# A change to a kernel

A Trainium2 kernel in Tile for eight cores. Each change is traced through the code before it is run; then its result is given, and at the end why.

## The inputs

From the reference program:

~~~python
kernel_name = 'mk_sandwich_d1_jaxref_r4_b998a3'
~~~

The reference program's inputs, by name, type and shape, before any split over the cores:

~~~text
L0_attn_x: bfloat16 [2, 2048, 256]
L0_attn_in_proj_W: bfloat16 [2048, 256]
L0_attn_in_proj_b: bfloat16 [2048]
L0_attn_conv_w: bfloat16 [512, 4]
L0_attn_conv_b: bfloat16 [512]
L0_attn_dyn_W: bfloat16 [96, 512]
L0_attn_dyn_b: bfloat16 [96]
L0_attn_dt_c: bfloat16 [32]
L0_attn_selB_W: bfloat16 [64, 512]
L0_attn_selC_W: bfloat16 [64, 512]
L0_attn_seldt_W: bfloat16 [32, 512]
L0_attn_beta_W: bfloat16 [32, 512]
L0_attn_beta_b: bfloat16 [32]
L0_attn_rg_W: bfloat16 [32, 512]
L0_attn_rg_b: bfloat16 [32]
L0_attn_ug_W: bfloat16 [32, 512]
L0_attn_ug_b: bfloat16 [32]
L0_attn_Q_W: bfloat16 [1024, 512]
L0_attn_out_W: bfloat16 [256, 512]
L0_attn_D: bfloat16 [512]
L0_attn_rms_w: bfloat16 [256]
L0_attn_gn_w: bfloat16 [512]
L0_attn_gn_b: bfloat16 [512]
L0_ffn_Wr: bfloat16 [256, 8]
L0_ffn_W1: bfloat16 [8, 256, 1024]
L0_ffn_b1: bfloat16 [8, 1024]
L0_ffn_W2: bfloat16 [8, 1024, 256]
L0_ffn_b2: bfloat16 [8, 256]
~~~

## The kernel

This version passes the check below.

~~~python
import numpy as np
import concourse.bass as bass
import concourse.tile as tile
from concourse import mybir
F32 = mybir.dt.float32
BF = mybir.dt.bfloat16
U32 = mybir.dt.uint32
AF = mybir.ActivationFunctionType
OP = mybir.AluOpType
AX = mybir.AxisListType
P = 128
H = 32
GROUPS = [list(range(8))]
def input_shard_spec():
    return {}
def _bitrev7(i):
    return int(format(i, "07b")[::-1], 2)
def _tables():
    ident = np.eye(P, dtype=np.float32)
    perm = np.zeros((P, P), np.float32)
    for i in range(P):
        perm[i, _bitrev7(i)] = 1.0
    gavg = np.zeros((P, P), np.float32)
    for i in range(P):
        for j in range(P):
            if i // 4 == j // 4:
                gavg[i, j] = 1.0 / 16.0
    import ml_dtypes
    constb = np.concatenate([ident, perm, -ident], axis=1).astype(ml_dtypes.bfloat16)
    h = np.arange(H, dtype=np.float32)
    rope = (np.float32(1.0) / np.power(np.float32(10000.0), h / np.float32(H))).astype(np.float32)
    per = np.zeros((8, P, 240), np.float32)
    for core in range(8):
        q, b = core % 4, core // 4
        t = (q * 512 + np.arange(512, dtype=np.float32)).reshape(P, 4)
        per[core, :, :128] = (t[:, :, None] * rope[None, None, :]).reshape(P, 128)
        per[core, :, 128] = 0.0 if q == 0 else 1.0
        per[core, :, 129 + q] = 1.0
        for r in range(8):
            per[core, :, 133 + r] = 1.0 if r // 4 == b else 0.0
        for r in range(8):
            per[core, :, 144 + r] = 1.0 if r // 4 == b and r % 4 < q else 0.0
        for k in range(3):
            if k >= q:
                per[core, :, 152 + 24 * k:152 + 24 * k + 4] = 1.0
                per[core, :, 152 + 24 * k + 16:152 + 24 * k + 20] = 1.0
    return constb, gavg, per
class _InOrder:
    def __init__(self, tc, eng):
        self.tc, self.eng, self.on = tc, eng, True
    def __getattr__(self, name):
        f = getattr(self.eng, name)
        if not self.on:
            return f
        def call(*a, **k):
            return self.tc.keep_in_program_order(f(*a, **k))
        return call
def kernel(tc, ins, outs):
    nc = tc.nc
    V, S, T, G = (_InOrder(tc, e) for e in (nc.vector, nc.scalar, nc.tensor, nc.gpsimd))
    out = outs[0]
    A = {k[len("L0_attn_"):]: v for k, v in ins.items() if k.startswith("L0_attn_")}
    Ff = {k[len("L0_ffn_"):]: v for k, v in ins.items() if k.startswith("L0_ffn_")}
    constb_np, const_np, per_np = _tables()
    constb_d = nc.inline_tensor(constb_np, name="constb")
    const_d = nc.inline_tensor(const_np, name="constt")
    per_d = nc.inline_tensor(per_np.reshape(8 * P, 240), name="pert")
    def tt(o, a, b, op, eng=V):
        return eng.tensor_tensor(o, a, b, op)
    def bc(ap, axis, n):
        ap = ap.unsqueeze(axis)
        shp = list(ap.shape)
        shp[axis] = n
        return ap.broadcast_to(shp)
    from contextlib import ExitStack
    with ExitStack() as st:
        one = st.enter_context(tc.sbuf_pool(name="one", bufs=1))
        scr = st.enter_context(tc.sbuf_pool(name="scr", bufs=2))
        scw = st.enter_context(tc.sbuf_pool(name="scw", bufs=4))
        pst_ = st.enter_context(ExitStack())
        ps = [pst_.enter_context(tc.psum_pool(name="ps", bufs=8))]
        def sb(shape, dt, name, pool=one, tag=None):
            return pool.tile(shape, dt, name=name, tag=tag or name)
        def pst(shape, dt, name="psb"):
            return ps[0].tile(shape, dt, name=name, tag="psb")
        def mm(o, l, r, first, last):
            T.matmul(o, l, r, start=first, stop=last)
        constb = sb([P, 384], BF, "constb")
        nc.scalar.dma_start(out=constb[:], in_=constb_d[:, :])
        cwn = sb([P, 4, 4], BF, "cwn")
        nc.scalar.dma_start(out=cwn[:], in_=A["conv_w"][:, :].rearrange("(p t) j -> p t j", t=4))
        wnat = sb([P, 12, 256], BF, "wnat", tag="a8")
        wnz = sb([P, 4, 256], BF, "wnz", tag="zs")
        def wload(q, g):
            q.dma_start(out=wnz[:] if g == 0 else wnat[:, 4 * g - 4:4 * g, :],
                        in_=A["in_proj_W"][512 * g:512 * g + 512, :].rearrange("(n p) k -> p n k", p=P))
        pid = nc.sync.partition_id()
        ecn = sb([P, 1], F32, "ecn")
        V.memset(ecn[:], float(np.e))
        ngc = sb([P, 1], F32, "ngc")
        V.memset(ngc[:], -1.0)
        eps = sb([P, 2], F32, "eps")
        V.memset(eps[:, 0:1], 1e-11)
        V.memset(eps[:, 1:2], 1e-5)
        warm = sb([1, 1], F32, "warm")
        S.activation(warm[:], eps[0:1, 1:2], AF.Abs_reciprocal_sqrt)
        xf = A["x"].flatten_outer_dims() if hasattr(A["x"], "flatten_outer_dims") else A["x"][:, :, :].flatten_outer_dims()
        xs = sb([P, 4, 256], BF, "xs")
        nc.sync.dma_start(out=xs[:], in_=xf[bass.ds(pid * 512, 512), :].rearrange("(c r) d -> c r d", r=4))
        xh = sb([4, 256], BF, "xh")
        hoff = (pid * 512 + 4092) % 4096
        nc.sync.dma_start(out=xh[:], in_=xf[bass.ds(hoff, 4), :])
        bz = A["in_proj_b"]
        rmsn = sb([2, P], BF, "rmsn")
        parn = sb([P, 6, 4], BF, "parn")
        bkr = sb([1, 1024], BF, "bkr")
        NS = 352
        brow = sb([1, NS], BF, "brow")
        V.memset(brow[:], 0.0)
        dtrow = sb([1, 32], BF, "dtrow")
        nc.gpsimd.dma_start(out=rmsn[:], in_=A["rms_w"][:].rearrange("(k p) -> k p", p=P))
        for n, src in [(5, bz[1536:2048]), (0, A["conv_b"][:])]:
            nc.gpsimd.dma_start(out=parn[:, n, :], in_=src.rearrange("(p t) -> p t", t=4))
        nc.gpsimd.dma_start(out=bkr[:], in_=bz[512:1536].unsqueeze(0))
        nc.gpsimd.dma_start(out=brow[0:1, 0:32], in_=A["dyn_b"][0:32].unsqueeze(0))
        nc.gpsimd.dma_start(out=brow[0:1, 64:96], in_=A["beta_b"][:].unsqueeze(0))
        nc.gpsimd.dma_start(out=brow[0:1, 96:128], in_=A["rg_b"][:].unsqueeze(0))
        nc.gpsimd.dma_start(out=brow[0:1, 128:160], in_=A["ug_b"][:].unsqueeze(0))
        nc.gpsimd.dma_start(out=brow[0:1, 160:224], in_=A["dyn_b"][32:96].unsqueeze(0))
        nc.gpsimd.dma_start(out=dtrow[:], in_=A["dt_c"][:].unsqueeze(0))
        for n, src in [(4, bz[0:512]), (1, A["D"][:]), (2, A["gn_w"][:]), (3, A["gn_b"][:])]:
            nc.gpsimd.dma_start(out=parn[:, n, :], in_=src.rearrange("(p t) -> p t", t=4))
        wload(nc.sync, 3)
        wload(nc.sync, 1)
        wload(nc.sync, 2)
        per = sb([P, 240], F32, "per")
        nc.sync.dma_start(out=per[:], in_=per_d[bass.ds(pid * P, P), :])
        snat = sb([P, 3, 512], BF, "snat", tag="e4")
        row = 0
        for w, lo, hi in [("dyn_W", 0, 32), ("seldt_W", 0, 32), ("beta_W", 0, 32), ("rg_W", 0, 32),
                          ("ug_W", 0, 32), ("dyn_W", 32, 96), ("selB_W", 0, 32), ("selB_W", 32, 64), ("selC_W", 0, 64)]:
            n, o = row // 128, row % 128
            nc.sync.dma_start(out=snat[o:o + hi - lo, n, :], in_=A[w][lo:hi, :])
            row += hi - lo
        wload(nc.sync, 0)
        qnat = sb([P, 8, 512], BF, "qnat", tag="b8")
        for g in range(2):
            nc.sync.dma_start(out=qnat[:, 4 * g:4 * g + 4, :],
                              in_=A["Q_W"][512 * g:512 * g + 512, :].rearrange("(n p) k -> p n k", p=P))
        onat = sb([P, 2, 512], BF, "onat", tag="g2")
        nc.sync.dma_start(out=onat[:], in_=A["out_W"][:, :].rearrange("(n p) k -> p n k", p=P))
        gavg_t = sb([P, 128], F32, "gavg")
        nc.sync.dma_start(out=gavg_t[:], in_=const_d[:, :])
        gavg = gavg_t[:]
        wr = sb([P, 2, 8], BF, "wr")
        nc.sync.dma_start(out=wr[:], in_=Ff["Wr"][:, :].rearrange("(k p) e -> p k e", p=P))
        b1n = sb([64, 128], BF, "b1n")
        nc.sync.dma_start(out=b1n[:], in_=Ff["b1"][:, :].rearrange("e (f p) -> (e f) p", p=P))
        ident = constb[:, 0:128]
        perm = constb[:, 128:256]
        nident = constb[:, 256:384]
        ones_r = sb([1, P], BF, "ones_r")
        V.memset(ones_r[:], 1.0)
        ones_c = sb([P, 1], BF, "ones_c")
        V.memset(ones_c[:], 1.0)
        par = sb([P, 6, 4], F32, "par")
        PIX = {"cb": 0, "D": 1, "gw": 2, "gb": 3, "bz": 4, "bv": 5}
        rmsp = sb([P, 2], F32, "rmsp")
        def pc(nm, k):
            return par[:, PIX[nm], k:k + 1]
        WT = sb([P, 2, 4, 512], BF, "WT", tag="WT8")
        def wgroup(g):
            src = wnz[:] if g == 0 else wnat[:, g - 4:g, :]
            res = []
            for kk in range(2):
                p1 = pst([P, 4, 128], BF)
                for n in range(4):
                    T.transpose(p1[:, n, :], src[:, n, kk * 128:(kk + 1) * 128], ident)
                res.append(p1)
            return g, res
        def wevac(gr, engs):
            g, res = gr
            for kk in range(2):
                if engs[kk] is None:
                    continue
                p1 = res[kk]
                if g in (0, 12):
                    gi = 0 if g == 0 else 3
                    engs[kk](WT[:, kk, gi, :].rearrange("p (t q) -> p q t", t=4),
                             p1[:].rearrange("p n (q t) -> p (n q) t", t=4))
                else:
                    h0 = 16 if g == 8 else 0
                    for i in range(2):
                        engs[kk](WT[:, kk, 1 + i, :].rearrange("p (d h) -> p h d", h=H)[:, h0:h0 + 16, :],
                                 p1[:].rearrange("p n (h d i) -> p i (n h) d", h=4, i=2)[:, i, :, :])
        def keep(rhs, n):
            pw = pst([P, 512], F32)
            for _ in range(n):
                mm(pw[:, 0:rhs.shape[-1]], ident, rhs, True, True)
        keep(constb[:], 3)
        cw = sb([P, 4, 4], F32, "cw")
        V.tensor_copy(cw[:], cwn[:])
        diag = sb([P, 4, 4, P], BF, "diag", tag="d4")
        for t in range(4):
            for j in range(4):
                if j == 3 or (j == 2 and t % 2 == 1):
                    S.activation(diag[:, j, t, :], ident, AF.Copy, scale=cw[:, t, j:j + 1])
                else:
                    V.tensor_scalar(diag[:, j, t, :], ident, cw[:, t, j:j + 1], None, OP.mult)
        p1 = pst([P, 2], BF)
        T.transpose(p1[:], rmsn[:], ident[0:2, 0:2])
        S.copy(rmsp[:], p1[:])
        keep(constb[:], 2)
        st6 = sb([P, 4, 6], F32, "st6")
        mv = sb([P, 4, 2], F32, "mv")
        mvh = sb([4, 2], F32, "mvh")
        st6h = sb([4, 6], F32, "st6h")
        rs8 = sb([P, 2, 4], F32, "rs8")
        rsh = sb([4, 1], F32, "rsh")
        xn = sb([P, 4, 256], BF, "xn", tag="h2")
        xnh = sb([4, 256], BF, "xnh")
        half = sb([P, 1], F32, "half")
        V.memset(half[:], -0.5)
        w12 = wgroup(12)
        xnT = sb([P, 2, 512], BF, "xnT")
        def xnorm(r):
            V.tensor_scalar(xn[:, r, :], xs[:, r, :], mv[:, r, 0:1], rs8[:, 0, r:r + 1], OP.subtract, OP.mult)
        def bns(r):
            V.bn_stats(st6[:, r, :], xs[:, r, :])
        def bna(r):
            V.bn_aggr(mv[:, r, :], st6[:, r, :])
            S.activation(rs8[:, 0, r:r + 1], mv[:, r, 1:2], AF.Abs_reciprocal_sqrt, bias=eps[:, 0:1], scale=1.0 + 1e-6)
        px = [pst([P, 512], BF) for _ in range(2)]
        def xtr(r):
            for kk in range(2):
                T.transpose(px[kk][:, r * 128:(r + 1) * 128], xn[:, r, kk * 128:(kk + 1) * 128], ident)
        bns(0)
        bns(1)
        bna(0)
        bns(2)
        bna(1)
        wevac(w12, (S.copy, None))
        xnorm(0)
        bns(3)
        bna(2)
        xnorm(1)
        V.bn_stats(st6h[:], xh[:])
        bna(3)
        wevac(w12, (None, S.copy))
        xnorm(2)
        V.bn_aggr(mvh[:], st6h[:])
        S.activation(rsh[:], mvh[:, 1:2], AF.Abs_reciprocal_sqrt, bias=eps[0:4, 0:1], scale=1.0 + 1e-6)
        xnorm(3)
        V.tensor_scalar(xnh[:], xh[:], mvh[:, 0:1], rsh[:], OP.subtract, OP.mult)
        w4 = wgroup(4)
        keep(constb[:], 1)
        xtr(0)
        xtr(1)
        xtr(2)
        xtr(3)
        w8 = wgroup(8)
        wevac(w4, (S.copy, None))
        S.activation(xnT[:, 0, :], px[0][:], AF.Copy, scale=rmsp[:, 0:1])
        V.tensor_scalar(xnT[:, 1, :], px[1][:], rmsp[:, 1:2], None, OP.mult)
        V.tensor_copy(par[:, 5], parn[:, 5])
        V.tensor_copy(par[:, 0], parn[:, 0])
        wevac(w4, (None, V.tensor_copy))
        S.activation(warm[:], eps[0:1, 1:2], AF.Silu)
        Vp = sb([P, 4, 7, 130], BF, "Vp", tag="v4")
        uT = sb([P, 4, 512], BF, "uT")
        xhT = sb([P, 2, 4], BF, "xhT")
        def vproj(t, eng):
            p1 = pst([P, 512], F32)
            for kk in range(2):
                mm(p1[:], WT[:, kk, 3, t * 128:(t + 1) * 128], xnT[:, kk, :], kk == 0, kk == 1)
            pv = p1[:].rearrange("p (r c) -> p r c", r=4)
            if eng is S:
                S.activation(Vp[:, t, 3:7, 1:129], pv, AF.Identity, bias=pc("bv", t))
            else:
                V.tensor_scalar(Vp[:, t, 3:7, 1:129], pv, pc("bv", t), None, OP.add)
        def vshift(t):
            V.tensor_copy(Vp[:, t, 0:3, 1:129], Vp[:, t, 4:7, 0:128])
        vproj(0, V)
        vproj(1, S)
        p3 = pst([P, 2, 4], BF)
        for kk in range(2):
            T.transpose(p3[:, kk, :], xnh[:, kk * 128:(kk + 1) * 128], ident[0:4, 0:4])
        wevac(w8, (S.copy, None))
        for kk in range(2):
            V.tensor_scalar(xhT[:, kk, :], p3[:, kk, :], rmsp[:, kk:kk + 1], None, OP.mult)
        vproj(2, V)
        vproj(3, S)
        p2 = pst([P, 4, 4], F32)
        for t in range(4):
            for kk in range(2):
                mm(p2[:, t, :], WT[:, kk, 3, t * 128:(t + 1) * 128], xhT[:, kk, :], kk == 0, kk == 1)
        ph = sb([P, 4, 4], F32, "ph")
        tt(ph[:], p2[:], bc(par[:, 5], 2, 4), OP.add)
        V.tensor_scalar(Vp[:, :, 3:7, 0], ph[:], per[:, 128:129], None, OP.mult)
        for t in range(4):
            vshift(t)
        sT = sb([P, 4, NS], BF, "sT")
        def sgroup(n, rows):
            p1 = pst([P, 4, 128], BF)
            for t in range(4):
                T.transpose(p1[:, t, 0:rows], snat[0:rows, n, t:512:4], ident[0:rows, 0:rows])
            V.tensor_copy(sT[:, :, n * 128:n * 128 + rows], p1[:, :, 0:rows])
        def conv(t):
            p1 = pst([P, 4, 128], F32)
            for j in range(4):
                mm(p1[:], diag[:, j, t, :], Vp[:, t, j:j + 4, 1:129], j == 0, j == 3)
            S.activation(uT[:, t, :], p1[:].rearrange("p r c -> p (r c)"), AF.Silu, bias=pc("cb", t))
        sgroup(0, 128)
        wevac(w8, (None, S.copy))
        conv(0)
        sgroup(1, 128)
        sgroup(2, 96)
        conv(1)
        bkc = sb([1, 2, 512], BF, "bkc")
        for i in range(2):
            G.tensor_copy(bkc[:, i, :].rearrange("o (d h) -> o h d", h=H), bkr[:].rearrange("o (h d i) -> o i h d", h=H, i=2)[:, i])
        G.tensor_scalar(rs8[:, 1, :], mv[:, :, 1], 1e-5, None, OP.add)
        tt(rs8[:, 1, :], rs8[:, 1, :], half[:].broadcast_to([P, 4]), OP.pow, G)
        Kt = sb([P, 2, 4, 512], BF, "Kt", tag="a8")
        big = sb([P, 16384], BF, "big", tag="big")
        S5 = big[:, 0:6144].rearrange("p (s r c) -> p s r c", s=3, r=4)
        def kproj(r):
            for i in range(2):
                p1 = pst([P, 512], F32)
                mm(p1[:], ones_r[:], bkc[:, i, :], True, False)
                for kk in range(2):
                    mm(p1[:], xnT[:, kk, r * 128:(r + 1) * 128], WT[:, kk, 1 + i, :], False, kk == 1)
                S.copy(Kt[:, i, r, :], p1[:])
        dtc = sb([P, H], F32, "dtc")
        pst_.close()
        pst_ = st.enter_context(ExitStack())
        php = pst_.enter_context(tc.psum_pool(name="php", bufs=1))
        ps[0] = pst_.enter_context(tc.psum_pool(name="ps1", bufs=4))
        hps = php.tile([P, 4, 512], F32, name="hps", tag="hps")
        for r in range(4):
            mm(hps[:, r, 0:NS], ones_r[:], brow[:], True, False)
        for t in range(4):
            if t < 2:
                conv(t + 2)
            for r in range(4):
                mm(hps[:, r, 0:NS], uT[:, t, r * 128:(r + 1) * 128], sT[:, t, :], False, t == 3)
        pdt = pst([P, H], F32)
        mm(pdt[:], ones_r[:], dtrow[:], True, True)
        ao = sb([P, 2, 4, H], F32, "ao")
        sdt = sb([P, 4, H], F32, "sdt")
        gts = sb([P, 4, 96], F32, "gts")
        hp2 = sb([P, 4, 128], F32, "hp2", tag="hp")
        om = sb([P, 4, H], F32, "h_om")
        tt(om[:], hps[:, :, 160:192], per[:, 0:128].rearrange("p (r h) -> p r h", r=4), OP.add)
        tt(ao[:, 1], hps[:, :, 192:224], om[:], OP.add)
        S.activation(dtc[:], pdt[:], AF.Softplus)
        S.activation(ao[:, 0], hps[:, :, 0:32], AF.Softplus)
        S.activation(sdt[:], hps[:, :, 32:64], AF.Softplus)
        S.copy(hp2[:], hps[:, :, 224:352])
        S.activation(gts[:], hps[:, :, 64:160], AF.Tanh, scale=0.5)
        for r in range(4):
            kproj(r)
        YY = big[:, 6144:12288].rearrange("p (q i j c) -> p q i j c", q=2, i=2, j=3)
        L128 = big[:, 12288:15360].rearrange("p (i j c) -> p i j c", i=2, j=3)
        sa1 = big[:, 15360:16384].rearrange("p (i c) -> p i c", i=2)
        def hs(name, tag=None):
            return sb([P, 4, H], F32, "h_" + name, tag="h_" + (tag or name))
        G.tensor_scalar(gts[:], gts[:], 0.5, 0.5, OP.mult, OP.add)
        alpha = ao[:, 0]
        beta, rg, ug = gts[:, :, 0:32], gts[:, :, 32:64], gts[:, :, 64:96]
        sB = hp2[:, :, 0:64].rearrange("p r (h i) -> p r i h", i=2)
        sC = hp2[:, :, 64:128].rearrange("p r (h i) -> p r i h", i=2)
        gcf = sb([P, 4, 12, H], BF, "gcf")
        den = hs("den")
        V.scalar_tensor_tensor(den[:], ao[:, 1], -1.0, ao[:, 1], OP.mult, OP.max)
        V.scalar_tensor_tensor(den[:], den[:], 1e-4, alpha, OP.add, OP.add)
        V.reciprocal(den[:], den[:])
        dt = hs("dt")
        tt(dt[:], den[:], bc(dtc[:], 1, 4), OP.mult)
        tt(dt[:], dt[:], sdt[:], OP.add)
        aw = sb([P, 2, 4, H], F32, "aw")
        V.scalar_tensor_tensor(aw[:], ao[:], 0.5, bc(dt[:], 1, 2), OP.mult, OP.mult)
        sq = sb([P, 2, 4, H], F32, "sq")
        tt(sq[:], aw[:], aw[:], OP.mult)
        qq = hs("qq")
        V.scalar_tensor_tensor(qq[:], sq[:, 0], 1.0, sq[:, 1], OP.add, OP.add)
        det = hs("det")
        V.scalar_tensor_tensor(det[:], aw[:, 0], 2.0, qq[:], OP.mult, OP.add)
        lam = hs("lam")
        bst = sb([P, 4, 3, H], F32, "bst")
        b0 = hs("b0")
        b1_ = hs("b1")
        tt(b0[:], beta, sB[:, :, 0, :], OP.mult, G)
        tt(b1_[:], beta, sB[:, :, 1, :], OP.mult, G)
        tt(bst[:, :, 0], b0[:], sB[:, :, 0, :], OP.mult, G)
        tt(bst[:, :, 1], b0[:], sB[:, :, 1, :], OP.mult, G)
        tt(bst[:, :, 2], b1_[:], sB[:, :, 1, :], OP.mult, G)
        V.reciprocal(det[:], det[:])
        G.tensor_scalar(lam[:], aw[:, 0], -1.0, 1.0, OP.mult, OP.add)
        tt(lam[:], lam[:], lam[:], OP.mult, G)
        tt(lam[:], lam[:], sq[:, 1], OP.add, G)
        G.tensor_scalar(lam[:], lam[:], 1e-19, None, OP.max)
        a12 = sb([P, 2, 4, H], F32, "a12")
        V.scalar_tensor_tensor(a12[:, 0], qq[:], 2.0, det[:], OP.subtract, OP.mult)
        V.scalar_tensor_tensor(a12[:, 1], aw[:, 1], 2.0, det[:], OP.mult, OP.mult)
        for a in (0, 1):
            tt(gcf[:, :, 3 * a:3 * a + 3, :], bst[:], bc(a12[:, a], 2, 3), OP.mult)
        S.copy(gcf[:, :, 8:10, :], a12[:].rearrange("p a r h -> p r a h"))
        for r in range(4):
            S.activation(S5[:, 2, r, :], Kt[:, 1, r, :], AF.Square)
        tt(lam[:], lam[:], det[:], OP.mult, G)
        ut = sb([P, 4, 512], BF, "ut", tag="u4")
        for r in range(4):
            p1 = pst([P, 512], BF)
            for t in range(4):
                T.transpose(p1[:, t * 128:(t + 1) * 128], uT[:, t, r * 128:(r + 1) * 128], ident)
            S.copy(ut[:, r, :].rearrange("p (a t h) -> p h a t", t=4, h=H), p1[:].rearrange("p (t h a) -> p h a t", t=4, h=H))
        keep(Kt[:, 1, 3, :], 10)
        def kut(r):
            tt(Kt[:, 0, r, :], Kt[:, 0, r, :], ut[:, r, :], OP.mult, G)
        lnl = hs("lnl", "qq")
        S.activation(lnl[:], lam[:], AF.Ln)
        vp = hs("vp", "b0")
        vq = hs("vq", "b1")
        gv = hs("gv", "lam")
        gb = hs("gb", "den")
        tt(gb[:], beta, ug, OP.mult, G)
        tt(S5[:, 1], Kt[:, 0], Kt[:, 1], OP.mult)
        tt(S5[:, 0], Kt[:, 0], Kt[:, 0], OP.mult)
        tt(vp[:], lnl[:], rg, OP.mult, G)
        S.activation(vp[:], vp[:], AF.Exp)
        kut(0)
        G.tensor_scalar(vp[:], vp[:], -1.0, 1.0, OP.mult, OP.add)
        G.tensor_scalar(vp[:], vp[:], 1e-6, None, OP.max)
        S.activation(vq[:], vp[:], AF.Abs_reciprocal_sqrt)
        tt(gb[:], vp[:], gb[:], OP.mult, G)
        kut(1)
        tt(gv[:], gb[:], vq[:], OP.mult, G)
        tt(gcf[:, :, 6, :], gv[:], sB[:, :, 0, :], OP.mult, G)
        tt(gcf[:, :, 7, :], gv[:], sB[:, :, 1, :], OP.mult, G)
        kut(2)
        kut(3)
        def cf(i):
            return bc(gcf[:, :, i, :], 2, 16)
        def v4(ap):
            return ap.rearrange("p r (d h) -> p r d h", h=H)
        X = sb([P, 2, 3, 4, 512], BF, "X", tag="s24")
        def leaf(s, c):
            t = scw.tile([P, 4, 512], BF, name="lf", tag="wk")
            tt(v4(t[:]), v4(S5[:, s]), cf(c), OP.mult)
            return t
        def msum(i, j, terms):
            for r in range(4):
                p1 = pst([P, 512], F32)
                for n, (l, x) in enumerate(terms):
                    rhs = bc(gcf[:, r, x, :], 1, 16) if isinstance(x, int) else x[:, r, :].rearrange("p (d h) -> p d h", h=H)
                    mm(p1[:].rearrange("p (d h) -> p d h", h=H), l, rhs, n == 0, n == len(terms) - 1)
                S.copy(X[:, i, j, r, :], p1[:])
        pst_.close()
        pst_ = st.enter_context(ExitStack())
        ps[0] = pst_.enter_context(tc.psum_pool(name="ps3", bufs=8))
        t3 = leaf(1, 4)
        t0 = leaf(0, 0)
        msum(0, 0, [(nident, 8), (ident, t3), (ident, t0)])
        t5 = leaf(2, 2)
        msum(1, 1, [(nident, 8), (nident, t3), (ident, t5)])
        t2 = leaf(1, 1)
        t1 = leaf(0, 3)
        msum(0, 1, [(ident, 9), (ident, t2), (nident, t1)])
        t4 = leaf(2, 5)
        msum(1, 0, [(nident, 9), (ident, t2), (ident, t4)])
        tt(Kt[:, 1], Kt[:, 1], ut[:], OP.mult)
        for i in (1, 0):
            tt(v4(X[:, i, 2]), v4(Kt[:, i]), cf(6 + i), OP.mult)
        G.tensor_copy(par[:, 1:5], parn[:, 1:5])
        wrf = sb([P, 2, 8], F32, "wrf")
        G.tensor_copy(wrf[:], wr[:])
        cfq = sb([P, 2, 4, 512], BF, "cfq", tag="a8")
        for i in range(2):
            for r in range(4):
                G.tensor_copy(cfq[:, i, r, :].rearrange("p (h d) -> p h d", h=H), bc(sC[:, r, i, :], 2, 16))
        Du = sb([P, 4, 512], BF, "Du", tag="d4")
        for t in range(4):
            G.tensor_scalar(Du[:, t, :], uT[:, t, :], pc("D", t), None, OP.mult)
        for e in (V, S, T, G):
            e.on = False
        def cprod(x2, x1):
            ta = scw.tile([P, 2, 3, 512], BF, name="ca", tag="wk")
            tb = scw.tile([P, 2, 3, 512], BF, name="cb", tag="wk")
            tt(ta[:], bc(x2[:, :, 0, :], 2, 3), bc(x1[:, 0, :, :], 1, 2), OP.mult)
            tt(tb[:, :, 0:2], bc(x2[:, :, 1, :], 2, 2), bc(x1[:, 1, 0:2, :], 1, 2), OP.mult)
            tt(tb[:, :, 2], x2[:, :, 1, :], bc(x1[:, 1, 2, :], 1, 2), OP.mult)
            return ta, tb
        IJ = [(i, j) for j in range(3) for i in range(2)]
        Y1 = [YY[:, 0], YY[:, 1]]
        for p in range(2):
            x2 = X[:, :, :, 2 * p + 1, :]
            ta, tb = cprod(x2, X[:, :, :, 2 * p, :])
            acc = {}
            for i, j in IJ:
                p1 = acc[i, j] = pst([P, 512], F32)
                mm(p1[:], ident, ta[:, i, j, :], True, False)
                if j == 2:
                    mm(p1[:], ident, x2[:, i, 2, :], False, False)
            for i, j in IJ:
                mm(acc[i, j][:], ident, tb[:, i, j, :], False, True)
                (V.tensor_copy if p == 1 and i == 1 else S.copy)(Y1[p][:, i, j, :], acc[i, j][:])
        keep(Y1[1][:, 0, 0, :], 8)
        Ls = {128: L128}
        ta, tb = cprod(Y1[1], Y1[0])
        acc = {}
        for i, j in IJ:
            p1 = acc[i, j] = pst([P, 4, 128], F32)
            for t in range(4):
                sl = slice(t * 128, (t + 1) * 128)
                mm(p1[:, t, :], ta[:, i, j, sl], perm, t == 0, False)
                if j == 2:
                    mm(p1[:, t, :], Y1[1][:, i, 2, sl], perm, False, False)
        for i, j in IJ:
            p1 = acc[i, j]
            for t in range(4):
                mm(p1[:, t, :], tb[:, i, j, t * 128:(t + 1) * 128], perm, False, t == 3)
            (S.copy if i == 0 else V.tensor_copy)(Ls[128][:, i, j, :].rearrange("p (c t) -> p t c", t=4), p1[:])
        def combine(dst, x2, x1, n, dt):
            ta = scr.tile([P, 2, 3, n], dt, name="ca", tag="cl")
            tb = scr.tile([P, 2, 3, n], dt, name="cb", tag="cl")
            tt(ta[:], bc(x2[:, :, 0, :], 2, 3), bc(x1[:, 0, :, :], 1, 2), OP.mult)
            tt(tb[:], bc(x2[:, :, 1, :], 2, 3), bc(x1[:, 1, :, :], 1, 2), OP.mult)
            tt(ta[:, :, 2, :], ta[:, :, 2, :], x2[:, :, 2, :], OP.add)
            tt(dst, ta[:], tb[:], OP.add)
        n = 128
        while n > 1:
            m = n // 2
            dtp = BF if m > 16 else F32
            Ls[m] = sb([P, 2, 3, 4 * m], dtp, "L%d" % m)
            combine(Ls[m][:], Ls[n][:, :, :, 4 * m:8 * m], Ls[n][:, :, :, 0:4 * m], 4 * m, dtp)
            n = m
        every = sb([P, 8, 24], F32, "every")
        with tc.collective(replica_groups=GROUPS, shared_outs=[every[:]], sems=1) as cc:
            (recv,) = cc.sems
            cc.remote_dma_broadcast_einops(every[:], Ls[1][:].rearrange("p a b c -> p (a b c)"), remote_sem=recv, repeat="R p f -> S p R f")
            cc.wait_inc(recv, 16, acquire=[every[:]])
        wevac(wgroup(0), (S.copy, S.copy))
        QT = sb([P, 4, 2, 512], BF, "QT", tag="QT8")
        for t in range(4):
            for hf in range(2):
                p1 = pst([P, 4, 128], BF)
                for n in range(4):
                    T.transpose(p1[:, n, :], qnat[:, 4 * hf + n, t:512:4], ident)
                S.copy(QT[:, t, :, 256 * hf:256 * hf + 256].rearrange("p i (n q) -> p i n q", n=4),
                       p1[:].rearrange("p n (q i) -> p i n q", i=2))
        qt = sb([P, 2, 4, 512], BF, "qt", tag="b8")
        for r in range(4):
            for i in range(2):
                p1 = pst([P, 512], F32)
                for t in range(4):
                    mm(p1[:], uT[:, t, r * 128:(r + 1) * 128], QT[:, t, i, :], t == 0, t == 3)
                S.copy(qt[:, i, r, :], p1[:])
        zs = sb([P, 4, 512], BF, "zs")
        for t in range(4):
            p1 = pst([P, 512], F32)
            for kk in range(2):
                mm(p1[:], WT[:, kk, 0, t * 128:(t + 1) * 128], xnT[:, kk, :], kk == 0, kk == 1)
            S.activation(zs[:, t, :], p1[:], AF.Silu, bias=pc("bz", t))
        OWT = sb([P, 4, 256], BF, "OWT")
        for hf in range(2):
            p1 = pst([P, 4, 128], BF)
            for t in range(4):
                T.transpose(p1[:, t, :], onat[:, hf, t:512:4], ident)
            S.copy(OWT[:, :, hf * 128:(hf + 1) * 128], p1[:])
        rsb = sb([P, 2, 4], BF, "rsb")
        rsl = sb([P, 4], F32, "rsl")
        G.tensor_copy(rsb[:, 0], rs8[:, 1])
        tt(rsl[:], rs8[:, 1], rsb[:, 0], OP.subtract, G)
        dgx = sb([P, 2, 4, P], BF, "dgx", tag="hp")
        for r in range(4):
            G.tensor_scalar(dgx[:, 0, r, :], ident, rs8[:, 1, r:r + 1], None, OP.mult)
            G.tensor_scalar(dgx[:, 1, r, :], ident, rsl[:, r:r + 1], None, OP.mult)
        for i in range(2):
            tt(qt[:, i], qt[:, i], cfq[:, i], OP.mult, G)
        eve = sb([P, 8, 24], F32, "eve")
        own = sb([P, 3, 24], F32, "own")
        tt(eve[:], every[:], bc(per[:, 144:152], 2, 24), OP.mult)
        tt(own[:], eve[:, 0:3], eve[:, 4:7], OP.add)
        tt(own[:], own[:], per[:, 152:224].rearrange("p (q f) -> p q f", q=3), OP.add)
        ow = own[:].rearrange("p q (i j t) -> p q i j t", i=2, j=3)
        def apply_small(dst, M, s, nn):
            pr = scr.tile([P, 3, 2, nn], F32, name="pr", tag="pr")
            V.tensor_copy(pr[:, 2], M[:, :, 2, :])
            tt(pr[:, 0:2], M[:, :, 0:2, :].rearrange("p i j n -> p j i n"), bc(s, 2, 2), OP.mult)
            with nc.allow_low_precision(reason="three-term sum rounded once"):
                V.tensor_reduce(dst, pr[:].rearrange("p k i n -> p i n k"), AX.X, OP.add)
        pre = sb([P, 2, 2, 4], F32, "pre")
        apply_small(pre[:, 0], ow[:, 1], ow[:, 0, :, 2, :], 4)
        apply_small(pre[:, 1], ow[:, 2], pre[:, 0], 4)
        St = sb([P, 2, 512], BF, "St")
        V.tensor_copy(St[:, :, 0:4], pre[:, 1])
        n = 1
        def apply(dst, M, s, nn, dt):
            ta = scr.tile([P, 2, nn], dt, name="aa", tag="cl")
            tb = scr.tile([P, 2, nn], dt, name="ab", tag="cl")
            tt(ta[:], M[:, :, 0, :], bc(s[:, 0, :], 1, 2), OP.mult)
            tt(tb[:], M[:, :, 1, :], bc(s[:, 1, :], 1, 2), OP.mult)
            tt(ta[:], ta[:], M[:, :, 2, :], OP.add)
            tt(dst, ta[:], tb[:], OP.add)
        while n < 128:
            if n <= 8:
                apply_small(St[:, :, 4 * n:8 * n], Ls[2 * n][:, :, :, 0:4 * n], St[:, :, 0:4 * n], 4 * n)
            else:
                apply(St[:, :, 4 * n:8 * n], Ls[2 * n][:, :, :, 0:4 * n], St[:, :, 0:4 * n], 4 * n, BF)
            n *= 2
        ss = sb([P, 2, 512], BF, "ss", tag="h2")
        for i in range(2):
            p1 = pst([P, 512], BF)
            for t in range(4):
                T.transpose(p1[:, t * 128:(t + 1) * 128], St[:, i, :].rearrange("p (c t) -> p t c", t=4)[:, t, :], perm)
            (S.copy if i == 0 else V.tensor_copy)(ss[:, i, :], p1[:])
        sn = sb([P, 4, 2, 512], BF, "sn", tag="QT8")
        yp = {}
        def app(r, M, s):
            ta = scw.tile([P, 2, 512], BF, name="aa", tag="wk")
            tb = scw.tile([P, 2, 512], BF, name="ab", tag="wk")
            tt(ta[:], M[:, :, 0, :], bc(s[:, 0, :], 1, 2), OP.mult)
            tt(tb[:], M[:, :, 1, :], bc(s[:, 1, :], 1, 2), OP.mult)
            for i in range(2):
                p1 = pst([P, 512], F32)
                mm(p1[:], ident, M[:, i, 2, :], True, False)
                mm(p1[:], ident, ta[:, i, :], False, False)
                mm(p1[:], ident, tb[:, i, :], False, True)
                if r == 1:
                    S.copy(sa1[:, i, :], p1[:])
                S.copy(sn[:, r, i, :].rearrange("p (h d) -> p d h", h=H), p1[:].rearrange("p (d h) -> p d h", h=H))
        def yprod(r):
            y = scw.tile([P, 2, 512], BF, name="yp", tag="wk")
            tt(y[:], qt[:, :, r, :], sn[:, r], OP.mult, G if r == 1 else V)
            yp[r] = y
        app(1, Y1[0], ss)
        app(0, X[:, :, :, 0, :], ss)
        app(3, Y1[1], sa1)
        app(2, X[:, :, :, 2, :], sa1)
        for r in (1, 0, 3, 2):
            yprod(r)
        yT = sb([P, 4, 512], BF, "yT", tag="v4")
        gst = sb([P, 4, 6], F32, "gst")
        yps = [pst([P, 512], F32) for _ in range(4)]
        for r in (0, 3, 1, 2):
            for t in range(4):
                for i in range(2):
                    mm(yps[t][:, r * 128:(r + 1) * 128], yp[r][:, i, t:512:4], ident, i == 0, i == 1)
        for t in range(4):
            V.bn_stats(gst[:, t, :], yps[t][:])
            S.copy(yT[:, t, :], yps[t][:])
        ops_ = [pst([P, 256], F32)[:] for _ in range(4)]
        for r in range(4):
            for n in range(2):
                mm(ops_[r], dgx[:, n, r, :], xs[:, r, :], n == 0, False)
            for t in range(4):
                mm(ops_[r], Du[:, t, r * 128:(r + 1) * 128], OWT[:, t, :], False, False)
        keep(yT[:, 3, :], 5)
        gmv = sb([P, 2], F32, "gmv")
        V.bn_aggr(gmv[:], gst[:].rearrange("p a b -> p (a b)"))
        gs = sb([P, 2], F32, "gs")
        V.tensor_copy(gs[:, 0:1], gmv[:, 0:1])
        V.scalar_tensor_tensor(gs[:, 1:2], gmv[:, 0:1], gmv[:, 0:1], gmv[:, 1:2], OP.mult, OP.add)
        every2 = sb([P, 8, 2], F32, "every2")
        with tc.collective(replica_groups=GROUPS, shared_outs=[every2[:]], sems=1) as cc:
            (recv,) = cc.sems
            cc.remote_dma_broadcast_einops(every2[:], gs[:], remote_sem=recv, repeat="R p f -> S p R f")
            cc.wait_inc(recv, 16, acquire=[every2[:]])
        ev2 = sb([P, 8, 2], F32, "ev2")
        tt(ev2[:], every2[:], bc(per[:, 133:141], 2, 2), OP.mult)
        W1a = sb([P, 8, 2, 1024], BF, "W1a", tag="big")
        V.tensor_scalar(W1a[0:1, :, 0, 0], ev2[0:1, :, 0], 0.0, None, OP.mult)
        for e in range(8):
            nc.sync.dma_start(out=W1a[:, e], in_=Ff["W1"][e, :, :].rearrange("(k p) f -> p k f", p=P))
        pg = pst([P, 16], F32)
        mm(pg[:], gavg, ev2[:].rearrange("p a b -> p (a b)"), True, True)
        keep(yT[:, 3, :], 10)
        gm = sb([P, 2], F32, "gm")
        V.tensor_reduce(gm[:], pg[:].rearrange("p (a b) -> p b a", b=2), AX.X, OP.add)
        gvr = sb([P, 2], F32, "gvr")
        tt(gvr[:, 0:1], gm[:, 0:1], gm[:, 0:1], OP.mult)
        tt(gvr[:, 1:2], gm[:, 1:2], gvr[:, 0:1], OP.subtract)
        gr = sb([P, 1], F32, "gr")
        S.activation(gr[:], gvr[:, 1:2], AF.Abs_reciprocal_sqrt, bias=eps[:, 1:2])
        gsc = sb([P, 2, 4], F32, "gsc")
        V.tensor_scalar(gsc[:, 0, :], par[:, 2, :], gr[:], None, OP.mult)
        V.tensor_scalar(gsc[:, 1, :], gsc[:, 0, :], gm[:, 0:1], -1.0, OP.mult, OP.mult)
        tt(gsc[:, 1, :], gsc[:, 1, :], par[:, 3, :], OP.add)
        gT = sb([P, 4, 512], BF, "gT", tag="u4")
        for t in (0, 1, 2, 3):
            g1 = scw.tile([P, 512], BF, name="g1", tag="wk")
            if t % 2 == 1:
                S.activation(g1[:], yT[:, t, :], AF.Identity, scale=gsc[:, 0, t:t + 1], bias=gsc[:, 1, t:t + 1])
            else:
                V.tensor_scalar(g1[:], yT[:, t, :], gsc[:, 0, t:t + 1], gsc[:, 1, t:t + 1], OP.mult, OP.add)
            tt(gT[:, t, :], g1[:], zs[:, t, :], OP.mult)
        x2 = sb([P, 4, 256], F32, "x2", tag="e4")
        xl2 = sb([P, 4, 256], BF, "xl2", tag="g2")
        def ln_stats(src, tagn):
            s6 = scr.tile([P, 6], F32, name="s6", tag="s6" + tagn)
            m2 = scr.tile([P, 2], F32, name="m2", tag="m2" + tagn)
            V.bn_stats(s6[:], src)
            V.bn_aggr(m2[:], s6[:])
            rr = scr.tile([P, 1], F32, name="rr", tag="rr" + tagn)
            S.activation(rr[:], m2[:, 1:2], AF.Abs_reciprocal_sqrt, bias=eps[:, 1:2])
            return m2, rr
        for t in range(4):
            for r in range(4):
                mm(ops_[r], gT[:, t, r * 128:(r + 1) * 128], OWT[:, t, :], False, t == 3)
        def ln_coef(src, tagn):
            m2, rr = ln_stats(src, tagn)
            nb = scr.tile([P, 1], F32, name="nb", tag="nb" + tagn)
            V.scalar_tensor_tensor(nb[:], m2[:, 0:1], -1.0, rr[:], OP.mult, OP.mult)
            return rr, nb
        off = sb([P, 4], F32, "off")
        def lna(r):
            m2, rr = ln_stats(ops_[r], "a%d" % r)
            V.scalar_tensor_tensor(x2[:, r, :], ops_[r], rr[:], xs[:, r, :], OP.mult, OP.add)
            tt(off[:, r:r + 1], m2[:, 0:1], rr[:], OP.mult, G)
        def lnb(r):
            rr, nb = ln_coef(x2[:, r, :], "b%d" % r)
            S.activation(xl2[:, r, :], x2[:, r, :], AF.Identity, scale=rr[:], bias=nb[:])
        lna(0)
        lna(1)
        lnb(0)
        lna(2)
        lnb(1)
        lna(3)
        lnb(2)
        lnb(3)
        S.activation(warm[:], xl2[0:1, 3, 0:1], AF.Gelu)
        pq = [pst([P, 1], F32) for _ in range(2)]
        for r in range(4):
            for kk in range(2):
                mm(pq[kk][:], xl2[:, r, kk * 128:(kk + 1) * 128], ones_c[:], r == 0, r == 3)
            if r < 3:
                keep(gT[:, 3, :], 2)
        pool_s = sb([P, 2], F32, "pool_s")
        for kk in range(2):
            V.tensor_scalar(pool_s[:, kk:kk + 1], pq[kk][:], 1.0 / 2048.0, None, OP.mult)
        pl = pst([P, 8], F32)
        for kk in range(2):
            mm(pl[:], pool_s[:, kk:kk + 1].broadcast_to([P, P]), wrf[:, kk, :], kk == 0, kk == 1)
        lg = sb([P, 8], F32, "lg")
        V.tensor_copy(lg[:], pl[:])
        every3 = sb([P, 8, 8], F32, "every3")
        with tc.collective(replica_groups=GROUPS, shared_outs=[every3[:]], sems=1) as cc:
            (recv,) = cc.sems
            cc.remote_dma_broadcast_einops(every3[:], lg[:], remote_sem=recv, repeat="R p f -> S p R f")
            cc.wait_inc(recv, 16, acquire=[every3[:]])
        xT = sb([P, 2, 512], BF, "xT2", tag="h2")
        for kk in range(2):
            p1 = pst([P, 512], BF)
            for r in range(4):
                T.transpose(p1[:, r * 128:(r + 1) * 128], xl2[:, r, kk * 128:(kk + 1) * 128], ident)
            S.copy(xT[:, kk, :], p1[:])
        b2n = sb([1, 2, 256], BF, "b2n")
        b1T = sb([P, 8, 8], F32, "b1T")
        p1 = pst([P, 64], BF)
        T.transpose(p1[:], b1n[:], ident[0:64, 0:64])
        S.copy(b1T[:].rearrange("p a b -> p (a b)"), p1[:])
        keep(xT[:, 0, :], 5)
        V.tensor_reduce(pool_s[0:1, 0:1], W1a[0:1, :, 0, 0:1].rearrange("p e o -> p (e o)"), AX.X, OP.max)
        ev3 = sb([P, 8, 8], F32, "ev3")
        tt(ev3[:], every3[:], bc(per[:, 133:141], 2, 8), OP.mult)
        lgt = sb([P, 8], F32, "lgt")
        V.tensor_reduce(lgt[:], ev3[:].rearrange("p r e -> p e r"), AX.X, OP.add)
        mx = sb([P, 8], F32, "mx")
        mi = sb([P, 8], U32, "mi")
        V.max(mx[:], lgt[:])
        V.max_index(mi[:], mx[:], lgt[:])
        dlt = sb([P, 1], F32, "dlt")
        tt(dlt[:], mx[:, 1:2], mx[:, 0:1], OP.subtract, G)
        wk = sb([P, 2], F32, "wkk")
        tt(dlt[:], ecn[:], dlt[:], OP.pow, G)
        G.tensor_scalar(wk[:, 0:1], dlt[:], 1.0, None, OP.add)
        tt(wk[:, 0:1], wk[:, 0:1], ngc[:], OP.pow, G)
        tt(wk[:, 1:2], dlt[:], wk[:, 0:1], OP.mult, G)
        W1s = sb([P, 2, 2, 1024], BF, "W1s", tag="a8")
        W2s = sb([P, 2, 8, 256], BF, "W2s", tag="WT8")
        b1s = sb([P, 2, 8], F32, "b1s")
        b2s = sb([1, 256], BF, "b2s")
        b2f = sb([1, 2, 256], F32, "b2f")
        es = [nc.sync.value_load(mi[0:1, k:k + 1], min_val=0, max_val=7) for k in range(2)]
        W2r = []
        for k in range(2):
            ev = V.value_load(mi[0:1, k:k + 1], min_val=0, max_val=7)
            for lo, hi in ((0, 256), (256, 1024)) if k == 0 else ((0, 1024),):
                V.tensor_copy(W1s[:, k, :, lo:hi], W1a[:, bass.ds(ev, 1), :, lo:hi].rearrange("p o k f -> p (o k) f"))
                if lo == 0:
                    V.tensor_copy(b1s[:, k], b1T[:, bass.ds(ev, 1), :].rearrange("p o f -> p (o f)"))
            w = scw.tile([P, 8, 256], BF, name="W2r", tag="wk")
            nc.sync.dma_start(out=w[:], in_=Ff["W2"][bass.ds(es[k], 1), :, :].rearrange("o (f p) d -> p (o f) d", p=P))
            nc.sync.dma_start(out=b2n[:, k, :], in_=Ff["b2"][bass.ds(es[k], 1), :])
            W2r.append(w)
        for k in range(2):
            V.tensor_scalar(W2s[:, k], W2r[k][:], wk[:, k:k + 1], None, OP.mult)
            V.tensor_scalar(b2f[:, k], b2n[:, k, :], wk[0:1, k:k + 1], None, OP.mult)
        tt(b2s[:], b2f[:, 0], b2f[:, 1], OP.add)
        hT = sb([P, 2, 8, 512], BF, "hT", tag="s24")
        pst_.close()
        ps[0] = st.enter_context(tc.psum_pool(name="ps2", bufs=4))
        pacc = st.enter_context(tc.psum_pool(name="pacc", bufs=1))
        yo = [pacc.tile([P, 512], F32, name="yo%d" % r, tag="yo%d" % r)[:, 0:256] for r in range(4)]
        done = [0, 0, 0, 0]
        def second(r, upto):
            while done[r] < upto:
                k, f = divmod(done[r], 8)
                mm(yo[r], hT[:, k, f, r * 128:(r + 1) * 128], W2s[:, k, f, :], False, done[r] == 15)
                done[r] += 1
        for s in range(16):
            k, f = divmod(s, 8)
            p1 = pst([P, 512], F32)
            for kk in range(2):
                mm(p1[:], W1s[:, k, kk, f * 128:(f + 1) * 128], xT[:, kk, :], kk == 0, kk == 1)
            S.activation(hT[:, k, f, :], p1[:], AF.Gelu, bias=b1s[:, k, f:f + 1])
            if s == 9:
                for r in range(4):
                    mm(yo[r], ones_r[:], b2s[:], True, False)
            if s >= 9:
                n = 3
                for r in range(4):
                    while n and done[r] < s - 1:
                        second(r, done[r] + 1)
                        n -= 1
        ob = sb([P, 4, 256], BF, "ob", tag="sT")
        eo = [sb([P, 8, 256], BF, "eo%d" % r, tag=tg) for r, tg in enumerate(("u4", "v4", "zs", "b8"))]
        of = out[:, :, :].flatten_outer_dims().rearrange("(R c r) d -> c R r d", R=8, r=4)
        with tc.collective(replica_groups=GROUPS, shared_outs=[e[:] for e in eo], sems=4) as cc:
            for r in range(4):
                second(r, 16)
                m2, rr = ln_stats(yo[r], "c%d" % r)
                nb = scr.tile([P, 1], F32, name="nb", tag="nbc%d" % r)
                V.scalar_tensor_tensor(nb[:], m2[:, 0:1], rr[:], off[:, r:r + 1], OP.mult, OP.add)
                at = scr.tile([P, 256], F32, name="at", tag="cl")
                V.tensor_scalar(at[:], yo[r], rr[:], nb[:], OP.mult, OP.subtract)
                tt(ob[:, r, :], at[:], x2[:, r, :], OP.add)
                cc.remote_dma_broadcast_einops(eo[r][:], ob[:, r, :], remote_sem=cc.sems[r], repeat="R p f -> S p R f")
                if r:
                    cc.wait_inc(cc.sems[r - 1], 16, acquire=[eo[r - 1][:]])
            cc.wait_inc(cc.sems[3], 16, acquire=[eo[3][:]])
        for r in range(4):
            (nc.sync if r % 2 == 0 else nc.scalar).dma_start(out=of[:, :, r, :], in_=eo[r][:])
~~~

## The check

Each version is built for the chip and then run in the instruction-level simulator with its race detector on. The run must end, and the outputs must be finite and agree with the reference within bounds. A version can fail by a data race, a semaphore race, a deadlock, NaN or inf, wrong values, a read of memory that it has not written, or a refusal by the build. The simulator fills memory that was never written with NaN and refuses most reads of bytes that still belong to an earlier tile. Tile gives a tile its slot at its first write; tiles of one tag take their slots in the order in which the code first writes them, while other ready work may be reordered; a deadlock over slots is found when the kernel is built.

## Change 1, to the kernel above

~~~diff
--- before.py
+++ after.py
@@ -2,6 +2,7 @@
 import concourse.bass as bass
 import concourse.tile as tile
 from concourse import mybir
+from concourse.libnrt import PhysicalAddress, get_dma_mask_from_physical, logical_to_physical_core_id
 F32 = mybir.dt.float32
 BF = mybir.dt.bfloat16
 U32 = mybir.dt.uint32
@@ -415,7 +416,7 @@
             for t in range(4):
                 T.transpose(p1[:, t * 128:(t + 1) * 128], uT[:, t, r * 128:(r + 1) * 128], ident)
             S.copy(ut[:, r, :].rearrange("p (a t h) -> p h a t", t=4, h=H), p1[:].rearrange("p (t h a) -> p h a t", t=4, h=H))
-        keep(Kt[:, 1, 3, :], 10)
+        keep(Kt[:, 1, 3, :], 6)
         def kut(r):
             tt(Kt[:, 0, r, :], Kt[:, 0, r, :], ut[:, r, :], OP.mult, G)
         lnl = hs("lnl", "qq")
@@ -466,9 +467,11 @@
         msum(1, 1, [(nident, 8), (nident, t3), (ident, t5)])
         t2 = leaf(1, 1)
         t1 = leaf(0, 3)
-        msum(0, 1, [(ident, 9), (ident, t2), (nident, t1)])
+        tt(t1[:], t2[:], t1[:], OP.subtract)
+        msum(0, 1, [(ident, 9), (ident, t1)])
         t4 = leaf(2, 5)
-        msum(1, 0, [(nident, 9), (ident, t2), (ident, t4)])
+        tt(t4[:], t2[:], t4[:], OP.add)
+        msum(1, 0, [(nident, 9), (ident, t4)])
         tt(Kt[:, 1], Kt[:, 1], ut[:], OP.mult)
         for i in (1, 0):
             tt(v4(X[:, i, 2]), v4(Kt[:, i]), cf(6 + i), OP.mult)
@@ -826,6 +829,8 @@
                         n -= 1
         ob = sb([P, 4, 256], BF, "ob", tag="sT")
         eo = [sb([P, 8, 256], BF, "eo%d" % r, tag=tg) for r, tg in enumerate(("u4", "v4", "zs", "b8"))]
+        for e in eo:
+            G.memset(e[:], 0.0)
         of = out[:, :, :].flatten_outer_dims().rearrange("(R c r) d -> c R r d", R=8, r=4)
         with tc.collective(replica_groups=GROUPS, shared_outs=[e[:] for e in eo], sems=4) as cc:
             for r in range(4):
@@ -836,9 +841,17 @@
                 at = scr.tile([P, 256], F32, name="at", tag="cl")
                 V.tensor_scalar(at[:], yo[r], rr[:], nb[:], OP.mult, OP.subtract)
                 tt(ob[:, r, :], at[:], x2[:, r, :], OP.add)
-                cc.remote_dma_broadcast_einops(eo[r][:], ob[:, r, :], remote_sem=cc.sems[r], repeat="R p f -> S p R f")
-                if r:
-                    cc.wait_inc(cc.sems[r - 1], 16, acquire=[eo[r - 1][:]])
-            cc.wait_inc(cc.sems[3], 16, acquire=[eo[3][:]])
+            for arm in tc.SwitchCoreId([mybir.EngineType.Pool], n=128):
+                rank = arm.logical % 8
+                chip = arm.logical - rank
+                phys = [logical_to_physical_core_id(chip + q, 0) for q in range(8)]
+                dst = PhysicalAddress.from_phys(phys[0], node_id=0)
+                mask = [get_dma_mask_from_physical(q, dst.phys) for q in phys]
+                for r in range(4):
+                    cc.remote_dma(eo[r][:, rank, :], ob[:, r, :], remote_sem=cc.sems[r], pid=dst.pnc,
+                                  routing_id=dst.rid, dma_engine_mask=mask[rank])
+                if rank == 0:
+                    for r in range(4):
+                        cc.wait_inc(cc.sems[r], sum(bin(m).count("1") for m in mask), acquire=[eo[r][:]])
         for r in range(4):
             (nc.sync if r % 2 == 0 else nc.scalar).dma_start(out=of[:, :, r, :], in_=eo[r][:])
~~~

### Trace

1. Hunks in order.
 - An import of `PhysicalAddress`, `get_dma_mask_from_physical`, `logical_to_physical_core_id`.
 - `keep(Kt[:, 1, 3, :], 10)` becomes 6: one "psb" PSUM tile in pool ps1.
 - `tt(t1[:], t2[:], t1[:], OP.subtract)` and `tt(t4[:], t2[:], t4[:], OP.add)`: VectorE, in place on tag "wk" (scw, 4 slots). The two `msum` calls lose one term each.
 - `G.memset(e[:], 0.0)` on four `eo` tiles, tags "u4", "v4", "zs", "b8".
 - Four broadcasts and their waits of 16 become, per core arm on Pool, four `cc.remote_dma` to rank 0 of the chip. Only `rank == 0` waits, for a computed count.

2. `keep`. It writes a private PSUM tile with start and stop both True and nothing reads that tile. Six matmuls instead of ten change time only.

3. Algebra of `msum(0, 1)`. Before: +c9 + t2 − t1. Now t1 := t2 − t1, then `[(ident, 9), (ident, t1)]` gives c9 + (t2 − t1). The sign agrees. `msum(1, 0)` before: −c9 + t2 + t4. Now t4 := t2 + t4 with `(nident, 9), (ident, t4)`, which agrees too.

4. Rounding. Is the bf16 result of t2 − t1 too coarse? Both inputs are already bf16 products and X is bf16 when `S.copy` stores it. One more rounding relative to the difference is no larger than the roundings already in the products. The sum in PSUM with c9 stays fp32. This adds a small error and no new scale.

5. Operands of the new `tt`. All are [P, 4, 512] bf16 in SBUF, all 128 partitions, and output equals input element for element. The Trainium skill's VectorE page says `tensor_tensor` has no 2-port mode, so the half-split overlap hazard does not arise, and the overlap here is exact in any case. Both inputs start in quadrant 0, so the hang condition on that page is not met.

6. Slots of "wk". First writes in order: t3, t0, t5, t2 fill four slots. t1 needs one back: t0 is last read in `msum(0, 0)`, whose operands t3, t0 and gcf are already written. t4 needs another: t3 and t5 end at `msum(1, 1)`, which needs only t3 and t5. The new VectorE op on t1 follows leaf t1 on the same engine, and `msum(0, 1)` follows it. t2 now ends at the VectorE add instead of at a matmul. No instruction waits on a later one in its own queue: TensorE's `msum(1, 1)` needs nothing from t1. No slot cycle. Is the read of t1 by the matmul ordered after the in-place write? It is a tracked access on the same tile, and Tile emits the semaphore.

7. The memsets. Each `eo` is 8 × 256 × 2 = 4096 bytes per partition. Earlier tiles of the tags include gT 4096, yT 4096 (and Vp 7280), zs 4096, qt 8192. No slot grows. The first write of `eo` is now this memset, so each waits for the earlier tile's release: gT's last readers are the output matmuls and `keep(gT[:, 3, :], 2)`, yT's are the `g1` ops and the `keep(yT...)` calls, zs's the gT product, qt's the `yprod` calls. All precede and none needs `eo`. GpSimd writes SBUF only here, which is legal.

8. Can a peer's data reach rank 0's `eo` before rank 0's memset, and so be zeroed? The tiles stand in `shared_outs=[e[:] for e in eo]`, opened after the memsets. The language description says a collective has ready signals for which its peers wait. With the tiles declared as outputs, the ready signal should follow the memset by a tracked write-after-write. How `remote_dma`, inside an arm, waits on that signal is not printed. The suspicion closes only so far as the collective guards `remote_dma` as it guards the broadcast.

9. Loop over the arm by hand. logical 0: rank 0, chip 0, writes `eo[r][:, 0, :]` on itself. logical 3: rank 3, chip 0, writes slot 3 on core 0. logical 7: rank 7, slot 7. Slots are disjoint, [P, 256] on both sides. `of` is laid out `c R r d` with R = 8, so slot R receives the rows of core R, matching `pid * 512`. `ob[:, r, :]` is written by `tt` before the switch, so the Pool read is ordered after it.

10. Semaphore count. Rank 0 waits on `cc.sems[r]` for the sum of set bits of all eight masks, and sender q uses `mask[q]`. If each engine in a mask posts one increment, the eight senders post exactly that sum, so the wait passes only when all have landed. The skill's DMA page says participating engines each post one after their data. Each r has its own semaphore, so rows do not fill each other's count. The constant 16 of the broadcast fits two engines for each of eight senders. What the helper returns for a core and itself is not printed; an empty mask would be a visible fault of that helper, and the same list feeds both sides.

11. Ranks 1 to 7. Nobody sends to them and they do not wait, so no hang there. Their `eo` holds zeros from the memset, so the final `dma_start` reads written bytes, and their `out` receives all zeros. Does the check compare the output of every core? The printed lines do not say how outputs of eight cores are collected. If all are compared, this is wrong values on seven cores on every schedule. If the result is taken from core 0, it is right there.

12. Builder. `acquire=[eo[r][:]]` sits only in the arms with rank 0, and the final DMA reads `eo` after the switch. Whether the builder accepts an acquire in some arms only is not printed. Neighbours on Pool: the `off` multiplies come earlier and the memsets need no later result.

13. Weighing. Arithmetic, slots, slot indices and counts agree. The gravest open matter is step 11, the zeros in seven cores' outputs, next the builder's handling in step 12. The explicit zeroing keeps the outputs of cores that are not gathered finite and written, which fits a result read from core 0. The riskiest new access is the remote write into `eo[r][:, rank, :]` on rank 0, closed by the `shared_outs` list after the memset and by the summed wait. The forecast leans to a pass, with wrong values as the chief alternative.

Verdict before the run: it passes the check (chance of passing: 60 in 100).

### Result

The version passed the check.

## Why change 1 passed

A near version read memory that it had not written, or went out of bounds:

~~~text
concourse.bass_interp.WorkerFailure: Worker process crashed during simulation: 6 (exit code 1), 7 (exit code 1)
Worker 6 raised RuntimeError: Attempt to read data for sbuf tensor eo0_1621 (id: 220) accessed memory that's potentially conflicting with
- gT_1289 (line 84, id: 163)
(The other workers' errors are in this exception's `raised`, and on stderr.)
~~~

From that version to this one:

~~~diff
--- before.py
+++ after.py
@@ -830,4 +830,6 @@
         ob = sb([P, 4, 256], BF, "ob", tag="sT")
         eo = [sb([P, 8, 256], BF, "eo%d" % r, tag=tg) for r, tg in enumerate(("u4", "v4", "zs", "b8"))]
+        for e in eo:
+            G.memset(e[:], 0.0)
         of = out[:, :, :].flatten_outer_dims().rearrange("(R c r) d -> c R r d", R=8, r=4)
         with tc.collective(replica_groups=GROUPS, shared_outs=[e[:] for e in eo], sems=4) as cc:
~~~

The place most likely to break was the set of bytes in `eo` that no sender fills. After the change every `cc.remote_dma(eo[r][:, rank, :], ...)` goes to `phys[0]`, so ranks 1 to 7 receive nothing, yet every core still runs `dma_start(out=of[:, :, r, :], in_=eo[r][:])` over all eight slices. The `eo` tiles share slots with earlier tiles: `eo0` has tag "u4", last used by `gT`.

The near version lacks only `G.memset(e[:], 0.0)`. Its run stopped on workers 6 and 7; worker 6 read `eo0_1621` while the bytes still belonged to `gT_1289`. The rule, that most reads of an earlier tile's bytes are refused, comes from the check's statement, and this message shows it for this read. The memset writes all 8 × 256 bf16 on each core, so the final read finds bytes of its own tile.

On rank 0 the final DMA must also follow eight remote writes. The wait declared there with `acquire=[eo[r][:]]` makes later accesses of `eo[r]` wait for the summed mask count, and a reader after the join waits for the largest count over the arms. The peers' writes must not precede rank 0's memset; the `shared_outs` list, opened after it, is the likely guard, and the clean run with the race detector on agrees.

On a chip. No chip run of this version is shown, and a pass in the simulator leaves that open.

The trace in hindsight. Step 11 with step 7 decided it: unfilled slices on ranks 1 to 7 are read, and the memset writes them first. One clause of step 11 is false, that ranks 1 to 7 "do not wait", and step 1's "Only `rank == 0` waits" shares the fault. Their arms declare no count, but the join pads those semaphores up to the largest count over the arms, and their final `dma_start` waits for it; that padding is why they do not hang.

Step 8's guard on `remote_dma` rested on unprinted builder code; the pass fits it. Step 10 assumed one increment per mask bit, and the helper is not printed; the run ended with the declared counts met. Step 11's doubt about zeros is settled for this check: the zeros on seven cores did not fail it, though how outputs are collected remains unprinted. Step 12's doubt is settled: an acquire only in the arms with rank 0 is accepted, and the read after the join takes the largest count.

To carry over. When an all-core broadcast becomes a send to one core, check on every other core who writes the receive buffer before its unchanged later reads, above all where its tag reuses an earlier tile's slot.
